# A change to a kernel

A Trainium2 kernel in raw Bass. Each change is traced through the code before it is run; then its result is given, and at the end why.

## The inputs

From the reference program:

~~~python
kernel_name = 'mk_adaln_d2_jaxref_r8_9ad184'
~~~

The reference program's inputs, by name, type and shape:

~~~text
L0_attn_x: float32 [8, 512, 128]
L0_ffn_shared_w1: float32 [512, 128]
L0_ffn_shared_b1: float32 [512]
L0_ffn_shared_w2: float32 [128, 512]
L0_ffn_shared_b2: float32 [128]
L0_ffn_router_w: float32 [8, 128]
L0_ffn_router_b: float32 [8]
L0_ffn_spec_w1: float32 [8, 512, 128]
L0_ffn_spec_b1: float32 [8, 512]
L0_ffn_spec_w2: float32 [8, 128, 512]
L0_ffn_spec_b2: float32 [8, 128]
L0_c: float32 [8, 128]
L0_wmod: float32 [128, 768]
L1_attn_W_qkv: float32 [16, 128, 24]
L1_attn_W_out: float32 [16, 8, 128]
L1_ffn_wf: float32 [128, 128]
L1_ffn_uf: float32 [128, 128]
L1_ffn_bf: float32 [128]
L1_ffn_wi: float32 [128, 128]
L1_ffn_ui: float32 [128, 128]
L1_ffn_bi: float32 [128]
L1_ffn_wc: float32 [128, 128]
L1_ffn_uc: float32 [128, 128]
L1_ffn_bc: float32 [128]
L1_ffn_wo: float32 [128, 128]
L1_ffn_uo: float32 [128, 128]
L1_ffn_bo: float32 [128]
L1_ffn_in_c: float32 [128]
L1_c: float32 [8, 128]
L1_wmod: float32 [128, 768]
~~~

## The kernel

This version passes the check below. Parts that the changes do not touch are left out, as marked.

~~~python
from contextlib import ExitStack
import numpy as np
import concourse.bass as bass
from concourse import mybir
F32 = mybir.dt.float32
F32R = mybir.dt.float32r
BF16 = mybir.dt.bfloat16
ALU = mybir.AluOpType
ACT = mybir.ActivationFunctionType
AX_X = mybir.AxisListType.X
P = 128
NB = 8
S = 512
D = 128
NT = S // P
NE = 9
NR = NE - 1
FF = 512
NC = FF // P
NU = NE * NC
VCH = (3,)
LAG = 3
RING = 6
NH = 16
HD = D // NH
LN_EPS = 1e-5
SIM_EPS = 1e-8
TINY = 1e-37
BIG = 1e30
NPART = 3
KROWS = NPART * NPART * HD
KMAX = KROWS + NPART
VW = 32
FG = 4
MAX_UNITS = [(0, (0, 1, 2, 3)), (1, (0, 1)), (1, (2, 3))] + [(t, (n,)) for t in (2, 3) for n in range(4)]
NM = NH // 4 * len(MAX_UNITS)
UNITS = [u for n in (0, 2) for u in (((n, 0, 0),), ((n, 1, 0), (n, 3, 3 * P)), ((n + 1, 0, 0),),
                                     ((n + 1, 1, 0), (n + 1, 3, 3 * P)), ((n, 2, 0), (n + 1, 2, 2 * P)))]
# ... lines 39 to 46 stand in the diff
A_TH, A_HT, A_COMB, A_RBC, A_EXP, A_OT = 5, 7, 10, 13, 19, 25
P_RSTD1, P_NORM, P_RSTD2 = 1, 8, 28
Y_AT = 8
def wait_low(eng, s, b, i):
    e, c = divmod(i, NC)
    mine = [j for j in range(NC) if (j in VCH) == (c in VCH)]
    eng.wait_ge(s["glv" if c in VCH else "gl"], NE * len(mine) * b + len(mine) * e + mine.index(c) + 1)
class Chain:
    def __init__(self, eng, sem, per, start=0):
        self.eng, self.sem, self.per, self.start = eng, sem, per, start
        self.base, self.n = start, 0
    def batch(self, b):
        assert self.n in (0, self.per), (self.n, self.per)
        self.base, self.n = self.start + b * self.per, 0
    def did(self, ins):
        ins.then_inc(self.sem, 1)
        self.n += 1
    def wait(self):
        self.eng.wait_ge(self.sem, self.base + self.n)
def layer0(nc, ins, X, modT, dram, out, stop):
    modrow_d, comb_d = dram("modrow_d", [NB, 4 * D]), dram("comb_d", [NR, S])
    with ExitStack() as ctx:
        def sb(name, shape, dt=F32):
            return ctx.enter_context(nc.sbuf_tensor(name, shape, dt))
        def sem(name):
            return ctx.enter_context(nc.semaphore("a_" + name))
        ident, ones, rank = sb("ident", [P, P]), sb("ones", [P, P]), sb("rank", [P, NR])
        w1h, w1l = sb("w1h", [P, NE, FF], F32R), sb("w1l", [P, NE, FF], F32R)
        w2h, w2l = sb("w2h", [P, NE, NC, D], F32R), sb("w2l", [P, NE, NC, D], F32R)
        b1, b2 = sb("b1", [P, NE, NC]), sb("b2", [P, NE])
        rw, rb = sb("rw", [P, NR]), sb("rb", [P, NR])
        cT, silu = sb("cT", [P, 2, NB]), sb("silu", [P, 2, NB])
        wmod = sb("wmod", [P, 2, 6, D])
        gmag = sb("gmag", [P, 2, NB])
        modrow, rmag = sb("modrow", [NB, 4, D]), sb("rmag", [NB, 2, D])
        BC = sb("BC", [P, NB, 4, D])
        half, eps, tiny = sb("half", [P, NT]), sb("eps", [P, NT]), sb("tiny", [P, NT])
        xs, x1 = sb("xs", [P, NT, D]), sb("x1", [P, NT, D])
        stats, mv, rstd = sb("stats", [P, NT, 6]), sb("mv", [P, NT, 2]), sb("rstd", [P, NT])
        n_tok, h_tok = sb("n_tok", [P, NT, D]), sb("h_tok", [P, NT, D])
        hT, rbc, oT = sb("hT", [P, S]), sb("rbc", [P, S]), sb("oT", [P, S])
        z_tok = oT[:, :].rearrange("p (t d) -> p t d", t=NT)
        n2, rn = sb("n2", [P, NT]), sb("rn", [P, NT])
        diag = sb("diag", [P, NT, P])
        R = sb("R", [P, NT, S])
        esum, rsum = sb("esum", [P, NT]), sb("rsum", [P, NT])
        h2T = sb("h2T", [P, S])
        h2h, h2l = sb("h2h", [P, S], F32R), sb("h2l", [P, S], F32R)
        L, Lb, key = sb("L", [P, NT, NR]), sb("Lb", [P, NT, NR]), sb("key", [P, NT, NR])
        sel1, sel2, comb = sb("sel1", [P, NT, NR]), sb("sel2", [P, NT, NR]), sb("comb", [P, NT, NR])
# ... lines 97 to 104 left out
        PS = ctx.enter_context(nc.psum_tensor("PS", [P, 8, 512], F32))
        AUX = PS[:, 0, :]
        def dots_bank(j):
            return PS[:, 1 + j % 2, :]
        def g_bank(i):
            return PS[:, 3 + i % 3, :]
        def y_bank(e):
            return PS[:, 6 + e % 2, :]
# ... lines 113 to 123 left out
        def _(sp):
# ... lines 125 to 143 left out
            def share_weights(b):
# ... lines 145 to 147 left out
                if isinstance(b, int) and b == 0:
# ... lines 149 to 166 left out
        def _(pool):
# ... lines 168 to 208 left out
            def pair(b, after=True):
                for i in range(NU):
                    low_part(b, i)
                    if after:
# ... lines 213 to 226 left out
        def _(act):
            act.wait_ge(s["early"], EARLY)
            act.activation(silu[:, :, :], cT[:, :, :], ACT.Tanh, scale=0.5).then_inc(s["tanhc"], 1)
            def copy_hT(b):
                act.wait_ge(s["hT_ps"], b + 1)
                act.copy(hT[:, :], AUX).then_inc(s["hT"], 1)
# ... lines 233 to 235 left out
            def copy_norms(b):
                act.wait_ge(s["rbc_ps"], b + 1)
                act.copy(rbc[:, :], AUX).then_inc(s["rbc"], 1)
# ... lines 239 to 242 left out
            def copy_oT(b):
                act.wait_ge(s["oT_ps"], b + 1)
                act.copy(oT[:, :], AUX).then_inc(s["oT"], 1)
# ... lines 246 to 248 left out
            def copy_combT(b):
                act.wait_ge(s["combT_ps"], b + 1)
                act.copy(combT[:, :], PS[0:NR, 1, :]).then_inc(s["combT"], 1)
            def gelu(b, i):
                e, c = divmod(i, NC)
                act.wait_ge(s["mm1"], NU * b + i + 1)
                if not (isinstance(b, int) and b == 0 and i < RING):
# ... lines 256 to 258 left out
            for e in range(NE):
                act.wait_ge(s[f"staged{e % 2}"], 32 * (e // 2) + 32)
                act.copy(w1h[:, e, :], stage[:, e % 2, 0, :]).then_inc(s["whi"], 1)
                act.copy(w2h[:, e, :, :].rearrange("p c d -> p (c d)"), stage[:, e % 2, 1, :]).then_inc(s["whi"], 1)
# ... lines 263 to 270 left out
            def pair(b, after=True):
                for i in range(NU):
# ... lines 273 to 277 left out
                    if after:
# ... lines 279 to 291 left out
        def _(pe):
            pe.wait_ge(s["early"], EARLY)
            pe.wait_ge(s["silu"], 1)
            for bank, k0, k1 in ((1, 0, 4), (2, 4, 6)):
                pe.matmul(PS[0:NB, bank, 0:(k1 - k0) * D], silu[:, 0, :],
                          wmod[:, 0, k0:k1, :].rearrange("p k d -> p (k d)"), start=True, stop=True)
            for l in range(2):
                for k in range(6):
                    i = pe.matmul(PS[:, 3, (l * 6 + k) * NB:(l * 6 + k + 1) * NB], wmod[:, l, k, :], silu[:, l, :],
                                  start=True, stop=True)
            i.then_inc(s["modps"], 1)
            def transposes(src, ready, bank=0):
                for t in range(NT):
                    i = pe.transpose(PS[:, bank, t * P:(t + 1) * P], src[:, t, :], ident[:, :])
# ... lines 306 to 309 left out
            def dots(b, j):
# ... lines 311 to 313 left out
                if j == 0 and not (isinstance(b, int) and b == 0):
                    pe.wait_ge(s["combT"], b)
                pe.matmul(dots_bank(j), hT[:, j * P:(j + 1) * P], hT[:, :], start=True, stop=True).then_inc(s["dots"], 1)
            def share_norms(b):
                pe.wait_ge(s["diag"], b + 1)
                pe.wait_ge(s["hT"], b + 1)
                for t in range(NT):
                    i = pe.matmul(PS[:, 0, t * P:(t + 1) * P], ones[:, :], diag[:, t, :], start=True, stop=True)
# ... lines 322 to 333 left out
            def router(b):
                pe.wait_ge(s["h2T"], b + 1)
                for t in range(NT):
                    i = pe.matmul(PS[:, 1, t * NR:(t + 1) * NR], h2T[:, t * P:(t + 1) * P], rw[:, :],
                                  start=True, stop=True)
                i.then_inc(s["logit_ps"], 1)
            def transpose_comb(b):
                pe.wait_ge(s["comb"], b + 1)
                for t in range(NT):
                    i = pe.transpose(PS[0:NR, 1, t * P:(t + 1) * P], comb[:, t, :], ident[:, :])
# ... lines 344 to 347 left out
            def first_product(b, i):
                e, c = divmod(i, NC)
                if i == 0:
                    pe.wait_ge(s["split"], b + 1)
                if isinstance(b, int) and b == 0 and c == 0:
                    pe.wait_ge(s["wlo"], e + 1)
                if not (isinstance(b, int) and b == 0 and i < 3):
# ... lines 355 to 359 left out
            def second_product(b, i):
                e, c = divmod(i, NC)
                wait_low(pe, s, b, i)
                if c == 0 and not (isinstance(b, int) and b == 0 and e < 2):
# ... lines 364 to 378 left out
            def pair(b, before=True, after=True):
                for i in range(NU):
# ... lines 381 to 387 left out
                    if before and i == T_Z:
                        transpose_z(b - 1)
                    if after:
# ... lines 391 to 394 left out
                        if T_DOTS <= i < T_DOTS + NT:
                            if before and i == T_DOTS + 1:
# ... lines 397 to 408 left out
            pair(0, before=False)
            with pe.Fori(1, NB - 1) as b:
                pair(b)
            pair(NB - 1, after=False)
            transpose_z(NB - 1)
        @block.vector
        def _(dve):
# ... lines 416 to 418 left out
            first.did(dve.scalar_tensor_tensor(out=silu[:, :, :], in0=silu[:, :, :], scalar=1.0, in1=cT[:, :, :],
                                               op0=ALU.add, op1=ALU.mult))
            first.wait()
            dve.tensor_scalar(silu[:, :, :], silu[:, :, :], 0.5, None, ALU.mult).then_inc(s["silu"], 1)
            dve.wait_ge(s["modps"], 1)
            def gate(dst, src, mag):
                first.did(dve.tensor_scalar(dst, src, 0.0, 2.0, ALU.is_ge, ALU.mult))
                first.wait()
                first.did(dve.scalar_tensor_tensor(out=mag, in0=dst, scalar=-1.0, in1=src, op0=ALU.add, op1=ALU.mult))
# ... lines 428 to 430 left out
                return dve.scalar_tensor_tensor(out=dst, in0=dst, scalar=-1.0, in1=mag, op0=ALU.add, op1=ALU.mult)
            ps_row = PS[0:NB, 1:3, :].rearrange("p a (k d) -> p (a k) d", d=D)
# ... lines 433 to 436 left out
            ps_T = PS[:, 3, 0:12 * NB].rearrange("p (l k b) -> p l k b", l=2, k=6)
# ... lines 438 to 456 left out
            def normalize(src, nth, b):
                dve.wait_ge(s["rstd"], 2 * b + nth)
                dve.wait_ge(s["stat"], 2 * b + nth)
                for t in range(NT):
                    i = dve.tensor_scalar(n_tok[:, t, :], src[:, t, :], mv[:, t, 0:1], rstd[:, t:t + 1],
                                          ALU.subtract, ALU.mult)
# ... lines 463 to 467 left out
            def tokens(b):
                ch.did(normalize(xs, 1, b))
                ch.wait()
                ch.did(dve.tensor_tensor(h_tok[:, :, :], n_tok[:, :, :], rows(1, b), ALU.mult))
                ch.wait()
                dve.tensor_tensor(h_tok[:, :, :], h_tok[:, :, :], rows(0, b), ALU.add).then_inc(s["htok"], 1)
            def norm_diagonals(b):
                dve.wait_ge(s["rn"], b + 1)
                for t in range(NT):
                    i = dve.tensor_scalar(diag[:, t, :], ident[:, :], rn[:, t:t + 1], None, ALU.mult)
                i.then_inc(s["diag"], 1)
            def products_of_norms(b):
                dve.wait_ge(s["rbc"], b + 1)
                for j in range(NT):
                    i = dve.tensor_scalar(R[:, j, :], rbc[:, :], rn[:, j:j + 1], 1.0 / SIM_EPS, ALU.mult, ALU.min)
                i.then_inc(s["R"], 1)
            def similarities(b, j):
                dve.wait_ge(s["dots"], NT * b + j + 1)
                dve.wait_ge(s["R"], b + 1)
                dve.tensor_tensor(R[:, j, :], dots_bank(j), R[:, j, :], ALU.mult).then_inc(s["sim"], 1)
            def attention_out(b):
# ... lines 489 to 492 left out
                for t in range(NT):
                    i = dve.scalar_tensor_tensor(out=n_tok[:, t, :], in0=PS[:, 0, t * P:(t + 1) * P],
                                                 scalar=rsum[:, t:t + 1], in1=h_tok[:, t, :], op0=ALU.mult, op1=ALU.add)
                ch.did(i)
                ch.wait()
                ch.did(dve.tensor_tensor(n_tok[:, :, :], n_tok[:, :, :], rows(2, b), ALU.mult))
# ... lines 499 to 502 left out
                ch.did(dve.tensor_scalar(X[:, b, :, :], x1[:, :, :], 1.0, None, ALU.mult))
            def second_tokens(b):
                normalize(x1, 2, b).then_inc(s["n2tok"], 1)
            def second_modulation(b):
                dve.wait_ge(s["h2_ps"], b + 1)
                dve.tensor_scalar(h2T[:, :], AUX, modT[:, 0, 4, bass.ds(b, 1)], modT[:, 0, 3, bass.ds(b, 1)], ALU.mult,
                                  ALU.add).then_inc(s["h2T"], 1)
            def split_h2(b):
                dve.wait_ge(s["h2T"], b + 1)
                if not (isinstance(b, int) and b == 0):
# ... lines 513 to 520 left out
            def first_largest(sel, src, top):
# ... lines 522 to 526 left out
                mo.did(dve.tensor_tensor(key[:, :, :], key[:, :, :], ranks, ALU.mult))
# ... lines 528 to 531 left out
            def route_first(b):
                mo.batch(b)
                dve.wait_ge(s["logit_ps"], b + 1)
                mo.did(dve.tensor_tensor(L[:, :, :], PS[:, 1, 0:NT * NR].rearrange("p (t e) -> p t e", t=NT),
                                         rb[:, :].unsqueeze(1).broadcast_to([P, NT, NR]), ALU.add))
                first_largest(sel1, L, m1)
            def route_second(b):
                mo.wait()
                mo.did(dve.scalar_tensor_tensor(out=Lb[:, :, :], in0=sel1[:, :, :], scalar=-BIG, in1=L[:, :, :],
                                                op0=ALU.mult, op1=ALU.add))
# ... lines 542 to 544 left out
            def route_weights(b):
                dve.wait_ge(s["th"], b + 1)
                dve.tensor_scalar(w1st[:, :], th[:, :], 0.5, 0.5, ALU.mult, ALU.add)
                mo.did(dve.tensor_scalar(w2nd[:, :], th[:, :], -0.5, 0.5, ALU.mult, ALU.add))
                mo.wait()
                mo.did(dve.tensor_tensor(sel1[:, :, :], sel1[:, :, :], each(w1st), ALU.mult))
                mo.did(dve.tensor_tensor(sel2[:, :, :], sel2[:, :, :], each(w2nd), ALU.mult))
                mo.wait()
                dve.tensor_tensor(comb[:, :, :], sel1[:, :, :], sel2[:, :, :], ALU.add).then_inc(s["comb"], 1)
            def high_part(b, i):
                dve.wait_ge(s["g"], NU * b + i + 1)
                if not (isinstance(b, int) and b == 0 and i < RING):
# ... lines 557 to 562 left out
            def expert_out(b, e):
                dve.wait_ge(s["mm2"], NU * b + NC * (e + 1))
                if e == 0:
                    if not (isinstance(b, int) and b == 0):
# ... lines 567 to 572 left out
                dve.scalar_tensor_tensor(out=tmp[:, e % 2, :], in0=y_bank(e), scalar=b2[:, e:e + 1],
                                         in1=WB[:, e - 1, :], op0=ALU.add, op1=ALU.mult).then_inc(s["y_used"], 1)
            def finish(b):
                dve.wait_ge(s["z_ps"], b + 1)
                dve.tensor_tensor(z_tok[:, :, :], PS[:, 2, :].rearrange("p (t d) -> p t d", t=NT), rows(3, b),
                                  ALU.mult).then_inc(s["z_used"], 1)
# ... lines 579 to 592 left out
            def pair(b, before=True, after=True):
                for i in range(NU):
# ... lines 595 to 601 left out
                    if before and i == V_Z:
                        finish(b - 1)
                    if after:
# ... lines 605 to 624 left out
                if after:
                    split_h2(b + 1)
                expert_out(b, NE - 1)
            pair(0, before=False)
            with dve.Fori(1, NB - 1) as b:
                pair(b)
            pair(NB - 1, after=False)
            finish(NB - 1)
def layer1(nc, ins, out, X, modT, dram, stop):
    q_d, k_d = dram("q_d", [NPART, HD, NH, S], BF16), dram("k_d", [NPART, NPART, HD, NH, S], BF16)
    mx_d, o_d = dram("mx_d", [NPART, NH * S], BF16), dram("o_d", [2, P, S])
    with ExitStack() as ctx:
        def sb(name, shape, dt=F32):
            return ctx.enter_context(nc.sbuf_tensor(name, shape, dt))
        def sem(name):
            return ctx.enter_context(nc.semaphore("b_" + name))
# ... lines 641 to 643 left out
        wq, wout = sb("wq", [P, 3, D]), sb("wout", [P, D])
# ... lines 645 to 649 left out
        h3 = sb("h3", [P, S])
        qf, kf, left = sb("qf", [P, S]), sb("kf", [P, S]), sb("left", [P, S])
        q3, k3 = sb("q3", [P, NPART, S], BF16), sb("k3", [P, NPART, S], BF16)
        QST, KST = sb("QST", [KMAX, 2, NH, S], BF16), sb("KST", [KMAX, 2, NH, S], BF16)
        VA = sb("VA", [P, 2, NT, NH, VW])
        nm = sb("nm", [P, 2, NH, NT])
        nmT, nleft = sb("nmT", [NH * NT, P]), sb("nleft", [NH * NT, P])
        nm3 = sb("nm3", [NH * NT, NPART, P], BF16)
        W = sb("W", [P, 2, UG, S])
        OT = sb("OT", [P, 2, S])
        Z, rz, zT = sb("Z", [P, HD + 1, S // HD]), sb("rz", [P, S // HD]), sb("zT", [P, S])
        stat4, mv4, rstd4 = sb("stat4", [P, NT, 6]), sb("mv4", [P, NT, 2]), sb("rstd4", [P, NT])
        n4 = sb("n4", [P, NT, D])
        h4 = sb("h4", [P, S])
        gates, cst = sb("gates", [P, 3, S]), sb("cst", [P, S])
        keep, new = sb("keep", [P, S]), sb("new", [P, S])
        XO, cu = sb("XO", [P, NB, S]), sb("cu", [P, S])
        PS = ctx.enter_context(nc.psum_tensor("PB", [P, 8, S], F32))
        B0, B1, B2 = PS[:, 0, :], PS[:, 1, :], PS[:, 2, :]
        OUT = (6, 7)
        names = ("loads wsum const eyes zero onesrow st3 rs3 n3 h3_ps h3 q_ps qf k_ps kf q3 k3 qd kd qst v_ps va sc mx nm_ps"
                 " nmT nm3 mxd mxs sT w pv po od z zT x3_ps x3 st4 rs4 n4 h4_ps h4 g_ps gate xo c cu_ps cu pre th hg"
                 " f_ps fin store pool_b dve_p dve_f dve_m dve_t").split()
        s = {n: sem(n) for n in names}
        block = ctx.enter_context(nc.Block())
        loads = [(eye[:, :], ins["ident"]), (wout[:, :], ins["wout"]),
                 (wq[:, :, :], ins["wq"]), (maskf[:, :, :], ins["mask"]), (gw[:, :, :], ins["gw"]),
                 (gbias[:, :], ins["gbias"])]
        LOADS = 16 * len(loads)
        def bodies(eng, body):
            body(0, 0, False, True)
            with eng.Fori(0, (NB - 2) // 2) as r:
                for k in range(2):
                    body(2 * r + k + 1, (k + 1) % 2, True, True)
            body(NB - 1, (NB - 1) % 2, True, False)
        @block.sync
        def _(sp):
            for dst, src in loads:
                sp.dma_start(dst, src).then_inc(s["loads"], 16)
            sp.wait_ge(s["const"], 1)
            for par in range(2):
                sp.dma_start(KST[KROWS:KMAX, par, :, :],
                             ones16[:, :].unsqueeze(1).broadcast_to([NPART, NH, S])).then_inc(s["onesrow"], 16)
            def stack(b, par):
                sp.wait_ge(s["q3"], b + 1)
                sp.dma_start(q_d.rearrange("s h n q -> (h n) s q"), q3[:, :, :]).then_inc(s["qd"], 16)
                sp.wait_ge(s["k3"], b + 1)
                for sq in range(NPART):
                    sp.dma_start(k_d[:, sq].rearrange("s h n q -> (h n) s q"), k3[:, :, :]).then_inc(s["kd"], 16)
                sp.wait_ge(s["qd"], 16 * b + 16)
                for sk in range(NPART):
                    sp.dma_start(QST[sk * NPART * HD:(sk + 1) * NPART * HD, par, :, :].rearrange("p n q -> p (n q)"),
                                 q_d.rearrange("s h n q -> (s h) (n q)")).then_inc(s["qst"], 16)
                sp.wait_ge(s["kd"], 48 * b + 48)
                sp.dma_start(KST[0:KROWS, par, :, :].rearrange("p n q -> p (n q)"),
                             k_d.rearrange("k s h n q -> (k s h) (n q)")).then_inc(s["qst"], 16)
            def share_maxima(b, par):
                sp.wait_ge(s["nm3"], b + 1)
# ... lines 708 to 720 stand in the diff
            share_maxima(0, 0)
# ... lines 722 to 729 stand in the diff
                    sp.wait_ge(s["fin"], FG * r + k + 1)
                    sp.dma_start(out[FG * r + k].rearrange("(t p) d -> p t d", p=P),
                                 X[:, FG * r + k, :, :]).then_inc(s["store"], 16)
            sp.wait_ge(s["store"], 16 * NB)
        @block.gpsimd
        def _(pool):
            pool.memset(half[:, :], -0.5)
            pool.memset(eps[:, :], LN_EPS)
            pool.memset(one[:, :], 1.0)
            pool.memset(nm[:, :, :, :], 0.0)
            pool.memset(ones16[:, :], 1.0).then_inc(s["const"], 1)
            pool.memset(VA[:, :, :, :, :], 0.0).then_inc(s["zero"], 1)
            pool.wait_ge(s["zero"], 1)
            for j in range(4):
                c = (j % 3) * (HD + 1) + HD
                i = pool.memset(VA[:, :, :, 4 * j:4 * j + 4, c:c + 1].rearrange("p a k n o -> p (a k) (n o)"), 1.0)
            i.then_inc(s["zero"], 1)
            ch = Chain(pool, s["pool_b"], 1)
            ch4 = Chain(pool, s["dve_p"], 1)
            def inverse_root(ch, dst, src, ready):
                ch.did(pool.tensor_tensor(dst, src, eps[:, :], ALU.add))
                ch.wait()
                pool.tensor_tensor(dst, dst, half[:, :], ALU.pow).then_inc(ready, 1)
            def rstd_third(b):
                ch.batch(b)
                pool.wait_ge(s["st3"], b + 1)
                inverse_root(ch, rstd3[:, :], mv3[:, :, 1], s["rs3"])
            def rstd_fourth(b):
                ch4.batch(b)
                pool.wait_ge(s["st4"], b + 1)
                inverse_root(ch4, rstd4[:, :], mv4[:, :, 1], s["rs4"])
            pool.wait_ge(s["const"], 1)
            rstd_third(0)
            def body(b, par, before, after):
                if after:
                    rstd_third(b + 1)
                if before:
                    rstd_fourth(b - 1)
            bodies(pool, body)
            rstd_fourth(NB - 1)
        @block.scalar
        def _(act):
            act.wait_ge(s["loads"], LOADS)
            def copy_q(b):
                act.wait_ge(s["q_ps"], b + 1)
# ... lines 775 to 791 stand in the diff
                    act.activation(gates[:, k, :], PS[:, k, :], ACT.Tanh, bias=gbh[:, k:k + 1] if k < 2 else gbias[:, 2:3],
                                   scale=0.5 if k < 2 else 1.0).then_inc(s["gate"], 1)
                act.wait_ge(s["g_ps"], 4 * b + 4)
                act.activation(XO[:, b, :] if isinstance(b, int) else XO[:, b, :], B0, ACT.Identity,
                               bias=gbias[:, 3:4]).then_inc(s["xo"], 1)
            copy_q(0)
            copy_k(0)
            def body(b, par, before, after):
                for v in range(NV):
                    exps(b, v)
                    if after and v == B_Q:
                        copy_q(b + 1)
                    if after and v == B_K:
# ... lines 805 to 811 stand in the diff
            act.copy(cu[:, :], PS[:, 4, :]).then_inc(s["cu"], 1)
            with act.Fori(0, NB // FG) as r:
                for k in range(FG):
                    act.wait_ge(s["pre"], FG * r + k + 1)
                    act.activation(W[:, 0, k, :], W[:, 0, k, :], ACT.Tanh).then_inc(s["th"], 1)
        @block.tensor
        def _(pe):
            pe.wait_ge(s["loads"], LOADS)
            pe.wait_ge(s["const"], 1)
            pe.matmul(PS[:, 0, 0:1], wout[:, :], one[:, :], start=True, stop=True).then_inc(s["wsum"], 1)
            def tiles(v):
                return v[:, :].rearrange("p (t q) -> p t q", t=NT)
            def transposes(bank, src, ready):
                for t in range(NT):
                    i = pe.transpose(bank[:, t * P:(t + 1) * P], src[:, t, :], eye[:, :])
                i.then_inc(ready, 1)
            def transpose_third(b):
                pe.wait_ge(s["n3"], b + 1)
                transposes(B0, n3, s["h3_ps"])
            def project_q(b):
# ... lines 832 to 843 stand in the diff
                if u == 0:
                    pe.wait_ge(s["qst"], 64 * b + 64)
                if u >= 2:
                    pe.wait_ge(s["mx"], NM * b + u - 1)
                cols = (t + 1) * P
                for i, n in enumerate(heads):
                    n += 4 * g4
                    c0 = i * cols
                    bank = PS[:, 1 + u % 2, :]
                    pe.matmul(bank[:, c0:c0 + cols], QST[0:KROWS, par, n, t * P:(t + 1) * P], KST[0:KROWS, par, n, 0:cols],
                              start=True, stop=False)
                    last = pe.matmul(bank[:, c0 + t * P:c0 + cols], eye16[:, :], mask16[:, :], start=False, stop=True)
                last.then_inc(s["sc"], 1)
            def transpose_maxima(b):
                pe.wait_ge(s["mx"], NM * b + NM)
                pe.transpose(PS[:, 0, 0:P], nm[:, :, :, :].rearrange("p a n t -> p (a n t)"), eye[:, :]).then_inc(s["nm_ps"], 1)
            def scores(b, par, v):
                if v == 0:
                    pe.wait_ge(s["mxs"], 16 * b + 16)
                    if not (isinstance(b, int) and b == 0):
                        pe.wait_ge(s["w"], NV * b)
                elif v >= 3:
                    pe.wait_ge(s["w"], NV * b + v - 2)
                for n, k, c0 in UNITS[v % UG]:
                    n += 4 * (v // UG)
                    bank, cols = PS[:, 3 + v % 3, :], (NT - k) * P
                    pe.matmul(bank[:, c0:c0 + cols], KST[:, par, n, k * P:(k + 1) * P], QST[:, par, n, k * P:S],
                              start=True, stop=False)
                    last = pe.matmul(bank[:, c0:c0 + P], eye16[:, :], maskT16[:, :], start=False, stop=True)
                last.then_inc(s["sT"], 1)
# ... lines 874 to 880 stand in the diff
                    for quad in range(4):
                        u, c0 = WHERE[quad, k]
                        last = pe.matmul(PS[32 * quad:32 * quad + 32, OUT[j // 3], k * P:S], VA[:, par, k, 4 * j + quad, :],
                                         W[:, j % 2, u, c0:c0 + (NT - k) * P], start=(k == 0 and j in (0, 3)),
# ... lines 885 to 890 stand in the diff
                pe.wait_ge(s["n4"], b + 1)
                transposes(B2, n4, s["h4_ps"])
            def gate_sums(b, k):
                if k == 0:
                    pe.wait_ge(s["h4"], b + 1)
                    pe.wait_ge(s["c"], b + 1)
                if k == 3:
                    pe.wait_ge(s["gate"], 3 * b + 1)
                    pe.matmul(B0, gw[:, 6, :], h4[:, :], start=True, stop=True).then_inc(s["g_ps"], 1)
                    return
                pe.matmul(PS[:, k, :], gw[:, 2 * k, :], h4[:, :], start=True, stop=False)
                pe.matmul(PS[:, k, :], gw[:, 2 * k + 1, :], cst[:, :], start=False, stop=True).then_inc(s["g_ps"], 1)
            pe.wait_ge(s["eyes"], 1)
            transpose_third(0)
            project_q(0)
            project_k(0)
            project_v(0)
            pe.wait_ge(s["onesrow"], 32)
            pe.wait_ge(s["va"], 1)
            for u in range(NM):
                row_scores(0, 0, u)
            transpose_maxima(0)
            def body(b, par, before, after):
                for v in range(NV):
                    scores(b, par, v)
                    if v >= UG and (v - C_LAG) % UG == UG - 1:
# ... lines 917 to 933 stand in the diff
                                if before and u == 0:
                                    pe.wait_ge(s["gate"], 3 * b)
                                if u == 0:
                                    pe.wait_ge(s["va"], b + 2)
                                row_scores(b + 1, 1 - par, u)
                if after:
                    if before:
                        pe.wait_ge(s["xo"], b)
                    transpose_maxima(b + 1)
                values(b, par, 3)
            bodies(pe, body)
            transpose_out(NB - 1)
            transpose_fourth(NB - 1)
            for k in range(4):
                gate_sums(NB - 1, k)
            pe.wait_ge(s["c"], NB + 1)
            pe.matmul(PS[:, 4, :], gw[:, 7, :], cst[:, :], start=True, stop=True).then_inc(s["cu_ps"], 1)
            with pe.Fori(0, NB // FG) as r:
                for k in range(FG):
                    pe.wait_ge(s["hg"], FG * r + k + 1)
                    transposes(PS[:, k, :], W[:, 0, k, :].rearrange("p (t q) -> p t q", t=NT), s["f_ps"])
        @block.vector
        def _(dve):
            dve.wait_ge(s["loads"], LOADS)
            dve.tensor_copy(eye16[:, :], eye[:, :])
            dve.tensor_copy(mask16[:, :], maskf[:, 0, :])
            dve.tensor_copy(maskT16[:, :], maskf[:, 1, :])
            dve.tensor_scalar(gbh[:, :], gbias[:, 0:2], 0.5, None, ALU.mult).then_inc(s["eyes"], 1)
            dve.memset(cst[:, :], 0.0)
            dve.wait_ge(s["wsum"], 1)
            dve.tensor_copy(wsum[:, :], PS[:, 0, 0:1])
            dve.drain()
            dve.tensor_scalar(yscale[:, :], modT[:, 1, 2, :], wsum[:, 0:1], None, ALU.mult)
            dve.tensor_scalar(cst[:, :], cst[:, :], gbias[:, 4:5], None, ALU.add).then_inc(s["c"], 1)
            fr, mx = Chain(dve, s["dve_f"], 6), Chain(dve, s["dve_m"], 3)
            rec = Chain(dve, s["dve_t"], 3)
            def statistics(b, stats, mv, ready):
                for t in range(NT):
                    dve.bn_stats(stats[:, t, :], X[:, b, t, :])
                dve.drain()
                for t in range(NT):
                    i = dve.bn_aggr(mv[:, t, :], stats[:, t, :])
                i.then_inc(ready, 1)
            def normalize(b, dst, mv, rstd, ready):
                for t in range(NT):
                    i = dve.tensor_scalar(dst[:, t, :], X[:, b, t, :], mv[:, t, 0:1], rstd[:, t:t + 1],
                                          ALU.subtract, ALU.mult)
                i.then_inc(ready, 1)
            def split(ch, parts, src, left, ready):
                ch.did(dve.tensor_copy(parts[:, 0, :], src))
                ch.wait()
                ch.did(dve.tensor_tensor(left, src, parts[:, 0, :], ALU.subtract))
                ch.wait()
                ch.did(dve.tensor_copy(parts[:, 1, :], left))
                ch.wait()
                dve.tensor_tensor(parts[:, 2, :], left, parts[:, 1, :], ALU.subtract).then_inc(ready, 1)
            def normalize_third(b):
                dve.wait_ge(s["rs3"], b + 1)
                dve.wait_ge(s["st3"], b + 1)
                normalize(b, n3, mv3, rstd3, s["n3"])
            def modulate(b, dst, bank, k, come, ready):
                dve.wait_ge(come, b + 1)
                dve.tensor_scalar(dst[:, :], bank, modT[:, 1, k + 1, bass.ds(b, 1)], modT[:, 1, k, bass.ds(b, 1)],
                                  ALU.mult, ALU.add).then_inc(ready, 1)
            def split_q(b):
                fr.batch(b)
                dve.wait_ge(s["qf"], b + 1)
                split(fr, q3, qf[:, :], left[:, :], s["q3"])
            def split_k(b):
                dve.wait_ge(s["kf"], b + 1)
                dve.wait_ge(s["q3"], b + 1)
# ... lines 1005 to 1011 stand in the diff
                i.then_inc(s["va"], 1)
            def maxima(b, u):
                g4, (t, heads) = u // len(MAX_UNITS), MAX_UNITS[u % len(MAX_UNITS)]
                dve.wait_ge(s["sc"], NM * b + u + 1)
                n0, k, cols = 4 * g4 + heads[0], len(heads), (t + 1) * P
                dve.tensor_reduce(nm[:, 0, n0:n0 + k, t], PS[:, 1 + u % 2, 0:k * cols].rearrange("p (k q) -> p k q", k=k),
                                  AX_X, ALU.max, negate=True).then_inc(s["mx"], 1)
            def split_maxima(b):
                dve.wait_ge(s["nm_ps"], b + 1)
                dve.tensor_copy(nmT[:, :], PS[0:NH * NT, 0, 0:P]).then_inc(s["nmT"], 1)
# ... lines 1022 to 1027 stand in the diff
                dve.drain()
                dve.scalar_tensor_tensor(out=zT[:, :].rearrange("p (r h) -> p h r", h=HD), in0=Z[:, 0:HD, :],
                                         scalar=yscale[:, bass.ds(b, 1)],
                                         in1=rz[:, :].unsqueeze(1).broadcast_to([P, HD, S // HD]),
                                         op0=ALU.mult, op1=ALU.mult).then_inc(s["zT"], 1)
            def add_attention(b):
                dve.wait_ge(s["x3_ps"], b + 1)
                dve.tensor_tensor(X[:, b, :, :], X[:, b, :, :], B1.rearrange("p (t d) -> p t d", t=NT),
                                  ALU.add).then_inc(s["x3"], 1)
                dve.drain()
                statistics(b, stat4, mv4, s["st4"])
            def normalize_fourth(b):
                dve.wait_ge(s["rs4"], b + 1)
                dve.wait_ge(s["st4"], b + 1)
                normalize(b, n4, mv4, rstd4, s["n4"])
            def recur(b):
                rec.batch(b)
                dve.wait_ge(s["gate"], 3 * b + 3)
                dve.wait_ge(s["g_ps"], 4 * b + 3)
                rec.did(dve.scalar_tensor_tensor(out=keep[:, :], in0=gates[:, 0, :], scalar=1.0, in1=cst[:, :], op0=ALU.add, op1=ALU.mult))
                rec.did(dve.scalar_tensor_tensor(out=new[:, :], in0=gates[:, 1, :], scalar=1.0, in1=gates[:, 2, :], op0=ALU.add, op1=ALU.mult))
                rec.wait()
                rec.did(dve.tensor_tensor(keep[:, :], keep[:, :], new[:, :], ALU.add))
                rec.wait()
                dve.tensor_scalar(cst[:, :], keep[:, :], 0.5, None, ALU.mult).then_inc(s["c"], 1)
            statistics(0, stat3, mv3, s["st3"])
            normalize_third(0)
            modulate(0, h3, B0, 0, s["h3_ps"], s["h3"])
            split_q(0)
            split_k(0)
            dve.wait_ge(s["zero"], 2)
            place_values(0, 0)
            for u in range(NM):
                maxima(0, u)
            split_maxima(0)
# ... lines 1063 to 1095 stand in the diff
            normalize_fourth(NB - 1)
            modulate(NB - 1, h4, B2, 3, s["h4_ps"], s["h4"])
            recur(NB - 1)
            dve.wait_ge(s["cu"], 1)
            dve.wait_ge(s["xo"], NB)
            with dve.Fori(0, NB // FG) as r:
                for k in range(FG):
                    b = FG * r + k
                    dve.tensor_tensor(W[:, 0, k, :], XO[:, b, :], cu[:, :], ALU.add).then_inc(s["pre"], 1)
                for k in range(FG):
                    b = FG * r + k
                    dve.wait_ge(s["th"], b + 1)
                    dve.tensor_scalar(W[:, 0, k, :], W[:, 0, k, :], modT[:, 1, 5, bass.ds(b, 1)], None,
                                      ALU.mult).then_inc(s["hg"], 1)
                for k in range(FG):
                    b = FG * r + k
                    dve.wait_ge(s["f_ps"], b + 1)
                    dve.tensor_tensor(X[:, b, :, :], X[:, b, :, :], PS[:, k, :].rearrange("p (t d) -> p t d", t=NT),
                                      ALU.add).then_inc(s["fin"], 1)
def build(nc, ins, out, stop=None):
    with ExitStack() as ctx:
        X = ctx.enter_context(nc.sbuf_tensor("X", [P, NB, NT, D], F32))
        modT = ctx.enter_context(nc.sbuf_tensor("modT", [P, 2, 6, NB], F32))
        def dram(name, shape, dt=F32):
            return nc.dram_tensor(name, shape, dt, kind="Internal").ap()
        layer0(nc, ins, X, modT, dram, out, stop)
        if stop != "A":
            layer1(nc, ins, out, X, modT, dram, stop)
def host_layout(v):
    a = {k: np.asarray(x) for k, x in v.items()}
    w1 = np.concatenate([a["L0_ffn_shared_w1"][None], a["L0_ffn_spec_w1"]])
    w2 = np.concatenate([a["L0_ffn_shared_w2"][None], a["L0_ffn_spec_w2"]])
    b1 = np.concatenate([a["L0_ffn_shared_b1"][None], a["L0_ffn_spec_b1"]])
    b2 = np.concatenate([a["L0_ffn_shared_b2"][None], a["L0_ffn_spec_b2"]])
    wqkv = a["L1_attn_W_qkv"].reshape(NH, D, 3, HD)
    return {
        "x": a["L0_attn_x"],
        "cT": np.stack([a["L0_c"].T, a["L1_c"].T], 1),
        "wmod": np.stack([a["L0_wmod"], a["L1_wmod"]], 1).reshape(D, 2, 6, D),
        "w1": w1.transpose(2, 0, 1),
        "w2": w2.reshape(NE, D, NC, P).transpose(3, 0, 2, 1),
        "b1": b1.reshape(NE, NC, P).transpose(2, 0, 1),
        "b2": b2.T,
        "rw": a["L0_ffn_router_w"].T,
        "rb": a["L0_ffn_router_b"][None],
        "wq": np.stack([wqkv[:, :, 0].transpose(1, 2, 0).reshape(D, NH * HD), wqkv[:, :, 1].transpose(1, 2, 0).reshape(D, NH * HD),
                        wqkv[:, :, 2].transpose(1, 0, 2).reshape(D, NH * HD)], 1),
        "wout": a["L1_attn_W_out"].reshape(NH * HD, D),
        "gw": np.stack([a["L1_ffn_" + n].T for n in ("wf", "uf", "wi", "ui", "wc", "uc", "wo", "uo")], 1),
# ... lines 1145 to 1163 left out
~~~

## The check

Each version is built for the chip and then run in the instruction-level simulator with its race detector on. The run must end, and the outputs must be finite and agree with the reference within bounds. A version can fail by a data race, a semaphore race, a deadlock, NaN or inf, wrong values, a read of memory that it has not written, or a refusal by the build. The simulator fills memory that was never written with NaN and refuses most reads of bytes that still belong to an earlier tile.

## Change 1, to the kernel above

~~~diff
--- before.py
+++ after.py
@@ -39,8 +39,8 @@
 WHERE = {(n, k): (u, c) for u, pieces in enumerate(UNITS) for n, k, c in pieces}
 UG = len(UNITS)
 NV = NH // 4 * UG
-C_LAG, C_H3, C_X3, C_Q, C_V, C_H4, C_G, C_MAX = 2, 1, 4, 5, 7, 11, (13, 14, 15, 17), 17
-B_Q, B_K, B_GATES, D_REC = 5, 6, 15, 4
+C_LAG, C_H3, C_Q, C_V, C_X3, C_H4, C_G0, C_G1, C_G2, C_G3, C_MAX = 2, 1, 3, 6, 9, 13, 15, 16, 17, 19, 17
+B_Q, B_K, B_GATES, D_REC, D_OUT = 4, 5, 17, 4, 40
 T_ROUTER, T_H, T_Z, T_COMB, T_NORM, T_DOTS, T_ATT, T_O, T_N = 0, 6, 5, 9, 12, 13, 21, 26, 31
 V_START, V_ROUTE1, V_TOK, V_ROUTE2, V_ROUTE3, V_Z, V_DIAG, V_R, V_SIM, V_OUT, V_TOK2, V_MOD = (
     0, 1, 4, 3, 7, 6, 10, 14, 15, 26, 29, 32)
@@ -708,13 +708,12 @@
                 sp.dma_start(mx_d.rearrange("s (k q) -> k s q", q=P), nm3[:, :, :]).then_inc(s["mxd"], 16)
                 sp.wait_ge(s["mxd"], 16 * b + 16)
                 sp.dma_start(QST[KROWS:KMAX, par, :, :].rearrange("p n q -> p (n q)"), mx_d).then_inc(s["mxs"], 16)
-            def reshape_out(b):
-                sp.wait_ge(s["po"], b + 1)
-                sp.dma_start(o_d.rearrange("a p q -> p a q"), OT[:, :, :]).then_inc(s["od"], 16)
-                sp.wait_ge(s["od"], 16 * b + 16)
-                for n in range(NH):
-                    j, quad = divmod(n, 4)
-                    bank, row = (0, 32 * quad + j * (HD + 1)) if j < 3 else (1, 32 * quad)
+            def reshape_out(b, bank):
+                sp.wait_ge(s["po"], 2 * b + bank + 1)
+                sp.dma_start(o_d[bank], OT[:, bank, :]).then_inc(s["od"], 16)
+                sp.wait_ge(s["od"], 32 * b + 16 * bank + 16)
+                for n in (range(0, 12), range(12, NH))[bank]:
+                    row = 32 * (n % 4) + (n // 4 % 3) * (HD + 1)
                     sp.dma_start(Z[n * HD:(n + 1) * HD, :, :],
                                  o_d[bank, row:row + HD + 1, :].rearrange("c (a r) -> a c r", a=HD)).then_inc(s["z"], 16)
             stack(0, 0)
@@ -722,8 +721,10 @@
             def body(b, par, before, after):
                 if after:
                     stack(b + 1, 1 - par)
+                reshape_out(b, 0)
+                if after:
                     share_maxima(b + 1, 1 - par)
-                reshape_out(b)
+                reshape_out(b, 1)
             bodies(sp, body)
             with sp.Fori(0, NB // FG) as r:
                 for k in range(FG):
@@ -775,17 +776,13 @@
                 act.activation(qf[:, :], B2, ACT.Copy, scale=float(HD) ** -0.5).then_inc(s["qf"], 1)
             def copy_k(b):
                 act.wait_ge(s["k_ps"], b + 1)
-                act.copy(kf[:, :], B0).then_inc(s["kf"], 1)
+                act.copy(kf[:, :], B1).then_inc(s["kf"], 1)
             def exps(b, v):
                 j = v // UG
                 act.wait_ge(s["sT"], NV * b + v + 1)
                 if v % UG == 0 and not (isinstance(b, int) and b == 0 and j < 2):
                     act.wait_ge(s["pv"], 4 * b + j - 1)
                 act.activation(W[:, j % 2, v % UG, :], PS[:, 3 + v % 3, :], ACT.Exp).then_inc(s["w"], 1)
-            def copy_out(b):
-                act.wait_ge(s["pv"], 4 * b + 4)
-                act.copy(OT[:, 0, :], PS[:, OUT[0], :])
-                act.copy(OT[:, 1, :], PS[:, OUT[1], :]).then_inc(s["po"], 1)
             def gates_of(b):
                 for k in range(3):
                     act.wait_ge(s["g_ps"], 4 * b + k + 1)
@@ -805,7 +802,6 @@
                         copy_k(b + 1)
                     if before and v == B_GATES:
                         gates_of(b - 1)
-                copy_out(b)
             bodies(act, body)
             gates_of(NB - 1)
             act.wait_ge(s["cu_ps"], 1)
@@ -832,12 +828,10 @@
                 pe.wait_ge(s["h3"], b + 1)
                 pe.matmul(B2, wq[:, 0, :], h3[:, :], start=True, stop=True).then_inc(s["q_ps"], 1)
             def project_k(b):
-                pe.matmul(B0, wq[:, 1, :], h3[:, :], start=True, stop=True).then_inc(s["k_ps"], 1)
+                pe.matmul(B1, wq[:, 1, :], h3[:, :], start=True, stop=True).then_inc(s["k_ps"], 1)
             def project_v(b):
-                if not (isinstance(b, int) and b < 2):
-                    pe.wait_ge(s["x3"], b - 1)
-                for t in range(NT):
-                    i = pe.matmul(B1[:, t * P:(t + 1) * P], h3[:, t * P:(t + 1) * P], wq[:, 2, :], start=True, stop=True)
+                for t in range(NT):
+                    i = pe.matmul(B0[:, t * P:(t + 1) * P], h3[:, t * P:(t + 1) * P], wq[:, 2, :], start=True, stop=True)
                 i.then_inc(s["v_ps"], 1)
             def row_scores(b, par, u):
                 g4, (t, heads) = u // len(MAX_UNITS), MAX_UNITS[u % len(MAX_UNITS)]
@@ -874,7 +868,7 @@
             def values(b, par, j):
                 pe.wait_ge(s["w"], NV * b + UG * (j + 1))
                 if j in (0, 3) and not (isinstance(b, int) and b == 0):
-                    pe.wait_ge(s["po"], b)
+                    pe.wait_ge(s["po"], 2 * b - 1 + j // 3)
                 if j == 0:
                     pe.wait_ge(s["va"], b + 1)
                 for k in range(NT):
@@ -885,6 +879,7 @@
                                          stop=(k == NT - 1 and j >= 2))
                 last.then_inc(s["pv"], 1)
             def transpose_out(b):
+                pe.wait_ge(s["kf"], b + 3) if not (isinstance(b, int) and b >= NB - 2) else None
                 pe.wait_ge(s["zT"], b + 1)
                 transposes(B1, tiles(zT), s["x3_ps"])
             def transpose_fourth(b):
@@ -917,17 +912,17 @@
                         values(b, par, (v - C_LAG) // UG)
                     if after and v == C_H3:
                         transpose_third(b + 1)
-                    if before and v == C_X3:
-                        transpose_out(b - 1)
                     if after and v == C_Q:
                         project_q(b + 1)
                         project_k(b + 1)
                     if after and v == C_V:
                         project_v(b + 1)
+                    if before and v == C_X3:
+                        transpose_out(b - 1)
                     if before and v == C_H4:
                         transpose_fourth(b - 1)
-                    if before and v in C_G:
-                        gate_sums(b - 1, C_G.index(v))
+                    if before and v in (C_G0, C_G1, C_G2, C_G3):
+                        gate_sums(b - 1, (C_G0, C_G1, C_G2, C_G3).index(v))
                     if after:
                         for u in range(NM):
                             if v == C_MAX + u // 2:
@@ -1005,7 +1000,7 @@
                 split(fr, k3, kf[:, :], left[:, :], s["k3"])
             def place_values(b, par):
                 dve.wait_ge(s["v_ps"], b + 1)
-                v_ps = B1.rearrange("p (k n h) -> p k n h", k=NT, h=HD)
+                v_ps = B0.rearrange("p (k n h) -> p k n h", k=NT, h=HD)
                 for j in range(4):
                     c = (j % 3) * (HD + 1)
                     i = dve.tensor_copy(VA[:, par, :, 4 * j:4 * j + 4, c:c + HD], v_ps[:, :, 4 * j:4 * j + 4, :])
@@ -1022,6 +1017,9 @@
                 mx.batch(b)
                 dve.wait_ge(s["nmT"], b + 1)
                 split(mx, nm3, nmT[:, :], nleft[:, :], s["nm3"])
+            def copy_out(b, bank):
+                dve.wait_ge(s["pv"], 4 * b + 3 + bank)
+                dve.tensor_scalar(OT[:, bank, :], PS[:, OUT[bank], :], 1.0, None, ALU.mult).then_inc(s["po"], 1)
             def scale_out(b):
                 dve.wait_ge(s["z"], 16 * NH * b + 16 * NH)
                 dve.reciprocal(rz[:, :], Z[:, HD, :])
@@ -1063,33 +1061,28 @@
             def body(b, par, before, after):
                 if after:
                     statistics(b + 1, stat3, mv3, s["st3"])
-                if before and not after:
-                    scale_out(b - 1)
-                if after:
                     normalize_third(b + 1)
-                if before and after:
-                    scale_out(b - 1)
-                if after:
                     modulate(b + 1, h3, B0, 0, s["h3_ps"], s["h3"])
-                if before:
-                    add_attention(b - 1)
-                if after:
                     split_q(b + 1)
                     split_k(b + 1)
-                if before:
-                    normalize_fourth(b - 1)
-                if after:
                     place_values(b + 1, 1 - par)
                 if before:
+                    scale_out(b - 1)
+                    add_attention(b - 1)
+                    normalize_fourth(b - 1)
                     modulate(b - 1, h4, B2, 3, s["h4_ps"], s["h4"])
                 if after:
                     for u in range(NM):
                         maxima(b + 1, u)
                         if before and u == D_REC:
                             recur(b - 1)
+                        if u == D_OUT:
+                            copy_out(b, 0)
                     split_maxima(b + 1)
-                elif before:
+                else:
                     recur(b - 1)
+                    copy_out(b, 0)
+                copy_out(b, 1)
             bodies(dve, body)
             scale_out(NB - 1)
             add_attention(NB - 1)
~~~

### Trace

1. Hunks in order.
 - Constants: C_Q=3, C_V=6, C_X3=9, C_H4=13, gates at 15, 16, 17 and 19, C_MAX=17 kept, B_Q=4, B_K=5, B_GATES=17, D_OUT=40.
 - SP: `reshape_out` is split by bank (semaphores po, od, z; buffers OT, o_d, Z), with bank 0 placed before `share_maxima(b + 1)`.
 - ACT: `copy_k` reads B1, and `copy_out` is removed.
 - PE: `project_k` writes B1. `project_v` writes B0 and loses its x3 wait.
 - PE: `values` waits po at `2 * b - 1 + j // 3`. `transpose_out` gains a kf wait and moves after `project_v`.
 - DVE: `place_values` reads B0, `copy_out` is new, and body work is reordered.

2. Sizes: UNITS gives 5 units for each of two n, so UG=10 and NV=40. MAX_UNITS has 11 entries, so NM=44. `C_MAX + u // 2` reaches 38 at u=43, inside 40. D_OUT=40 is below 44, so `copy_out(b, 0)` runs once. In the last body the `else` runs it, and `before` is true there. Values j=0, 1, 2 fall at v=11, 21, 31, and j=3 at the body's end.

3. Counts of po: DVE adds one per bank.
 - Bank 0 of b makes 2b+1, which is SP's `2 * b + bank + 1`. Bank 1 makes 2b+2.
 - `values(b, par, 0)` waits 2b-1, which is bank 0 of b-1. j=3 waits 2b, which is bank 1 of b-1. At b=1 these are 1 and 2; at b=7, 13 and 14.
 - `OUT[j // 3]` sends j=0..2 to bank 6 and j=3 to bank 7. So pv >= 4b+3 finishes bank 6 and 4b+4 finishes bank 7, as `4 * b + 3 + bank` asks. While DVE reads bank 6, `values(b, par, 3)` writes only bank 7.

4. od and z: od is 32b+16 after bank 0 and 32b+32 after bank 1. Each od DMA is waited for before the next is issued, so no od wait is met by another DMA's partial increments. z receives 12+4 DMAs, 256 per batch, matching `16 * NH * b + 16 * NH`. Rows: n=11 gives 96+18=114 in bank 0. n=12 gives `12 // 4 % 3`=0, row 0 of bank 1. Both equal the old mapping.

5. Does early `reshape_out(b, 0)` overwrite Z while `scale_out(b - 1)` reads it? SP waits for po=2b+1, incremented by a DVE instruction that follows `scale_out(b - 1)`. The Trainium skill's TensorE page gives VectorE a strict FIFO, and that po comes at completion of the later instruction. The reciprocal and multiply over Z are therefore finished. OT and o_d from b-1 are free too: `scale_out(b - 1)` needed all 256 z increments of b-1, each bank's issued only after that bank's od wait and completed after reading o_d.

6. B1 in a middle body, b=3.
 - `project_k(4)` at v=3 follows maxima of batch 3, because `transpose_maxima(3)` waited mx=44*3+44.
 - ACT `copy_k(4)` brings kf to 5. `transpose_out(2)` waits kf >= 2+3 = 5, so it cannot overwrite B1 early.
 - At b=6 the argument is still the loop value 5, and the wait is 8, supplied by `copy_k(7)`. For arguments 6 and 7 the wait is skipped. No later project_k exists, and row scores of 7 were drained by mx.
 - `gate_sums(2, 1)` writes B1 after h4 of batch 2, which follows `add_attention(2)` on DVE.
 - `row_scores(4, ...)` waits for gate=9, all three gates of batch 2.
 In body 0 there is no gate wait: can `row_scores(1, 0, 0)` overwrite k in B1? It waits for qst=128, which needs the KST DMA, then kd, k3, `split_k`, and kf=2. Closed. The prologue has the same chain with qst=64.

7. B0: `transpose_third(b + 1)` waits for n3, which follows `split_maxima(b)` on DVE. `project_v` at v=6 follows `project_q`'s `pe.wait_ge(s["h3"], b + 1)`, so modulate has read B0. Who protects v_ps until `place_values` reads it? The next writer is `gate_sums(b - 1, 0)` at v=15. It waits for h4=b, and that modulate is later on DVE than `place_values(b + 1, 1 - par)`. `gate_sums` k=3 waits for the first gate. `transpose_maxima(b + 1)` follows xo=b, and `row_scores` u=0 waited va=b+2. In body 0 that va wait already protects B0, and it suffices.

8. B2: `transpose_fourth(b - 1)` at v=13 overwrites q. n4 follows `split_q(b + 1)`, which waited qf=b+2, so ACT's read is over. `gate_sums` k=2 follows h4's read. Row scores in B2 come after gate=3b, or in body 0 after qst.

9. Cycle test at v=1..13. DVE order is h3, split_q, split_k, place_values, scale_out, add_attention, n4, h4.
 - PE supplies h3_ps at 1, q_ps and k_ps at 3, v_ps at 6, x3_ps at 9 and h4_ps at 13. The two orders agree.
 - ACT copies q after exps 4 and k after exps 5. PE's scores v need only exps up to v-3, so k's copy is available before v=9.
 - SP has finished `reshape_out(b - 1, 1)` if po=2b came. `values(b - 1, par, 3)` stands ahead of body b on PE, so z can complete.
 - Pool does third then fourth, the order in which DVE now consumes them.

10. Cycle test at v=15..19. ACT enters `gates_of` after exps 17. PE at 17 has issued scores 17 and gate sums 0..2 before waiting gate=3b. ACT then waits for g_ps 4b. PE reaches `gate_sums` k=3 at v=19 needing w up to 40b+17, while ACT has supplied 40b+18. DVE's recur after u=4 needs nothing later than these gates.

11. Cycle test at the end. `copy_out(b, 0)` after u=40 needs values j=2 at PE v=31, ahead of row unit 40 at v=37. SP has already issued `stack(b + 1)`, so qst is not trapped behind its new po wait. Next come maxima 43, nm_ps, `split_maxima`, and `share_maxima(b + 1)`. PE then runs values 3, for which po=2b already exists. DVE `copy_out(b, 1)` releases SP. Scores of b+1 need mxs, which SP issues before `reshape_out(b, 1)`. No cycle appears.

12. ACT's removed copies: the tail's bank reuse might have relied on them. `values(7, par, 3)` waits w=320 on PE, later in ACT order than `gates_of(6)`, so B0, B1 and B2 are read by then. VA's parity is protected because v_ps of b+1 follows values of b-1 on PE. Batch 7's tail keeps scale, add, fourth and recur in order.

13. Operand legality: the new `dve.tensor_scalar` has one fp32 PSUM input, an fp32 SBUF output and an immediate multiply by 1.0. The Trainium skill's PSUM page allows VectorE such a read. k=0 of j=0 and j=3 writes all 512 columns in all four quadrants, so both copied banks are fully written. `o_d[bank]` and `OT[:, bank, :]` are both [128, 512] fp32. No allocation grows.

14. Forecast: no fault was found. The riskiest new access is `transpose_out(b - 1)` writing B1 after ACT's k copy, closed by `pe.wait_ge(s["kf"], b + 3)`. Next is the early Z refill, closed by po coming after `scale_out(b - 1)` on DVE. The version should pass.

Verdict before the run: it passes the check (chance of passing: 92 in 100).

### Result

The version passed the check.

## Why change 1 passed

A near version deadlocked:

~~~text
DeadlockException: Deadlock detected!
simulate(): machine quiescent with 16 timeline(s) still parked — deadlock:
  Core 0: PE waits for ACT, ACT waits for PE.
  The program has branches, so an instruction said to be still to come may never run.
  Core 0: PE is stuck at I-5231 (Matmult, kernel.py:864): b_w (Sem190) is 56 and must be >= 57. ACT I-3873 (Activation, kernel.py:785) adds 1 on each pass of its loop, and ACT is stuck in that loop at I-7898; 119 more instructions would add to it.
  Core 0: ACT is stuck at I-7898 (FusedRegOps, just before kernel.py:792): b_g_ps (Sem203) is 3 and must be >= 4. PE I-5169 (Matmult, kernel.py:897) adds 1 on each pass of its loop, and PE is stuck i
~~~

From that version to this one:

~~~diff
--- before.py
+++ after.py
@@ -41,5 +41,5 @@
 NV = NH // 4 * UG
 C_LAG, C_H3, C_Q, C_V, C_X3, C_H4, C_G0, C_G1, C_G2, C_G3, C_MAX = 2, 1, 3, 6, 9, 13, 15, 16, 17, 19, 17
-B_Q, B_K, B_GATES, D_REC, D_OUT = 4, 5, 15, 2, 40
+B_Q, B_K, B_GATES, D_REC, D_OUT = 4, 5, 17, 4, 40
 T_ROUTER, T_H, T_Z, T_COMB, T_NORM, T_DOTS, T_ATT, T_O, T_N = 0, 6, 5, 9, 12, 13, 21, 26, 31
 V_START, V_ROUTE1, V_TOK, V_ROUTE2, V_ROUTE3, V_Z, V_DIAG, V_R, V_SIM, V_OUT, V_TOK2, V_MOD = (
~~~

The tightest place is the ACT/PE exchange around the output gate. `gates_of(b - 1)` ends by waiting for `g_ps` 4b, and only `gate_sums` k=3 supplies the fourth. PE issues that sum at v=19 (`C_G3`), behind `scores(b, par, 19)`, which waits `pe.wait_ge(s["w"], NV * b + v - 2)`, that is 40b+17.

ACT enters `gates_of` after the exponential of unit `B_GATES`. With `B_GATES` 17 it has already added 40b+18, so PE passes `scores` 19, issues the sum, and ACT goes on.

With `B_GATES` 15, ACT enters with only 40b+16. At b=1 that is 56 against a needed 57, and `b_g_ps` stands at 3 against 4. These are exactly the message's figures: PE waits for ACT and ACT waits for PE.

The rule comes from the code's counts, and the message confirms it. `B_GATES` is the deciding number. By the code 16 would also give 57 (not run). `D_REC` also changed, but the message names no DVE wait. DVE's `recur` needs gate 3b, which PE already awaits before `row_scores` u=0 at v=17, so by the code 2 or 4 closes no cycle (separate effect not run).

The trace in hindsight. The forecast was right. Step 10 decided it: 40b+17 needed, 40b+18 supplied, a margin of one exponential; the near version is short by one. One detail of step 6 is false: body 0 has `par` 0 and calls `row_scores(b + 1, 1 - par, u)`, so the call is `row_scores(1, 1, 0)`, not `row_scores(1, 0, 0)`. The waits that the step counts do not depend on the parity, so its conclusion stands. Step 14 ranks `transpose_out` on B1 as the riskiest access, and the near version's message says nothing about that; its wait does hold by count (argument 2 needs kf=5, from `copy_k(4)`). The pass settles, for the simulator, the cycle doubts of steps 9 to 11 and the reuse of B0, B1, B2 and Z in steps 5 to 8. It does not settle the chip. No step rested on left-out lines.

To carry over. When a change moves where one in-order engine enters a block of waits, count what it has signalled by then against what the other engine needs before it reaches the instruction that meets the block's last wait.
